# A change to a kernel

A Trainium2 kernel in raw Bass. Each change is traced through the code before it is run; then its result is given, and at the end why.

## The inputs

From the reference program:

~~~python
kernel_name = 'mk_adaln_ffn_d1_seqx_r4_e3c43f'
~~~

The reference program's inputs, by name, type and shape:

~~~text
x: float32 [16, 256, 512]
cond_2048: float32 [16, 512]
L0_cond_W_emb: float32 [512, 1024]
L0_cond_b_emb: float32 [1024]
L0_cond_g_norm: float32 [512]
L0_cond_W_qkv: float32 [512, 1536]
L0_cond_g_q: float32 [32]
L0_cond_g_k: float32 [32]
L0_cond_W_out: float32 [512, 512]
L0_ffn_w_fc: float32 [2048, 512]
L0_ffn_w_proj: float32 [512, 2048]
~~~

## The kernel

This version passes the check below. Parts that the changes do not touch are left out, as marked.

~~~python
from contextlib import ExitStack
import concourse.bass as bass
from concourse import mybir
F32 = mybir.dt.float32
F32R = mybir.dt.float32r
F16 = mybir.dt.float16
BF16 = mybir.dt.bfloat16
ACT = mybir.ActivationFunctionType
ALU = mybir.AluOpType
AX = mybir.AxisListType.X
P = 128
B, N, D = 16, 256, 512
HEADS = 16
DH = D // HEADS
F = 4 * D
TT = N // P
KT = D // P
FT = F // P
HPG = P // DH
GROUPS = HEADS // HPG
QKV_W = 3 * D
EPS = 1e-6
LOGIT_SCALE = DH ** -0.5
UNITS = FT // 2
VW = DH + 1
MROW = 3 * DH
STACK_ROWS = MROW + 1
ROW_COPIES = 4
LO_Q, HI_Q, HI_K, LO_K = range(4)
V_SCALE = 16.0
WO_SCALE = 16.0
XN_SCALE = 16.0
Y_SCALE = V_SCALE * WO_SCALE
PIECES = [(0, 0), (0, 1), (1, 0), (1, 1)]
MAX_AFTER_PART = [(), (0, 1), (2, 3), (4, 5)]
MAX_AFTER_UNIT = [(6, 7), (8, 9), (10, 11), (12, 13), (14, 15), (), (), ()]
MAX_TURN_UNIT = 5
BEHIND = 2
QKV = [[("qkv", n, k) for k in range(KT)] for n in range(4)]
V = [[("v", t, k) for k in range(KT)] for t in range(TT)]
PROJ0, PROJ1 = [[("proj", t, e) for e in range(UNITS)] for t in range(TT)]
EARLY = 2
FILLER = [QKV[1][0:2], QKV[1][2:4], PROJ1[0:2], PROJ1[2:3],
          QKV[2][0:2], QKV[2][2:3], QKV[2][3:4] + PROJ1[3:4], PROJ1[4:5],
          QKV[3][0:2], QKV[3][2:4], PROJ1[5:6], PROJ1[6:7],
          V[0][0:2], V[0][2:3], V[0][3:4] + PROJ1[7:8], PROJ0[0:EARLY]]
END = V[1][0:1] + [HEADS - 2] + V[1][1:2] + [HEADS - 1] + V[1][2:4]
SQUARE_AT = {0: 0, 2: 1, 7: 2, 10: 3}
NORM_AT = {3: 0, 5: 1, 10: 2, 12: 3}
TURN_AT = {4: ("piece", 0), 5: ("stats", 0), 6: ("heads", 0), 7: ("piece", 1), 8: ("rms", 0),
           10: ("heads", 1), 11: ("piece", 2), 13: ("piece", 3), 14: ("heads", 2)}
FOLD_AT, STAT_AT, OUT1_AT, RMS_AT = 2, 8, 15, 3
FC_AT = {0: (0, 1), 6: (2,), 7: (3,)}
ABS_AT = {8: 0, 10: 1, 12: 2, 14: 3}
def place(h):
    return h % HPG * GROUPS + h // HPG
def nth(b, per, k):
    return b * per + k
def tile_no(t):
    return TT - t
def live(b):
    return b is not None and not (isinstance(b, int) and b < 0)
def stages(i):
    if not isinstance(i, int):
        return i - 2, i - 1, i, i + 1, i + 2
    return tuple(b if 0 <= b < B else None for b in range(i - 2, i + 3))
def turn_uses(i):
    _, ffn, att, qkv, pre = stages(i)
    runs = {"y": ffn, "stats": ffn, "max": att, "heads": att, "piece": qkv, "rms": pre}
    uses = [("y", 0), ("y", 1), ("max", 0)] + [TURN_AT[slot] for slot in sorted(TURN_AT)] + [("heads", 3)]
    return [use for use in uses if runs[use[0]] is not None]
FULL = len(turn_uses(1))
def turn_base(i):
    if isinstance(i, int):
        return sum(len(turn_uses(j)) for j in range(-2, i))
    return (i - 1) * FULL + turn_base(1)
def turn(i, use):
    return turn_base(i) + turn_uses(i if isinstance(i, int) else 1).index(use)
def adaln_ffn_kernel(nc, x, xT, condT, w_emb, b_emb, g_norm, g_qk, w_qkv, w_out, w_fcT, w_projT, out):
    with ExitStack() as ctx:
        def sb(name, shape, dt=F32):
            return ctx.enter_context(nc.sbuf_tensor(name, shape, dt))
        def bank(name):
            return ctx.enter_context(nc.psum_tensor(name, [P, 512], F32))
        def sem(name):
            return ctx.enter_context(nc.semaphore(name))
        wq_hi = sb("wq_hi", [P, KT, QKV_W], F32R)
        wq_lo = sb("wq_lo", [P, KT, QKV_W], F32R)
        wo_hi = sb("wo_hi", [P, KT, D], F16)
        wo_lo = sb("wo_lo", [P, KT, D], F16)
# ... lines 91 to 95 left out
        half = sb("half", [P, HEADS])
# ... lines 97 to 101 left out
        mod_a = sb("mod_a", [P, KT, B])
        mod_s = sb("mod_s", [P, KT, B])
        cur_a = sb("cur_a", [P, KT])
        cur_s = sb("cur_s", [P, KT])
# ... lines 106 to 113 left out
        xT_sb = sb("xT_sb", [P, KT, N])
        xtok = sb("xtok", [P, TT, D])
        xres = sb("xres", [P, TT, D])
        junk = sb("junk", [P, D], BF16)
        ssx = sb("ssx", [P, TT])
        msx = sb("msx", [P, TT])
        rx = sb("rx", [P, TT])
        xn_hi = sb("xn_hi", [P, KT, N], F32R)
        xn_lo = sb("xn_lo", [P, KT, N], F32R)
# ... lines 123 to 138 left out
        oT_hi = sb("oT_hi", [P, GROUPS, N], F16)
        oT_lo = sb("oT_lo", [P, GROUPS, N], F16)
        bn = sb("bn", [P, TT, 6])
        mv = sb("mv", [P, TT, 2])
        var1 = sb("var1", [P, TT])
        rs1 = sb("rs1", [P, TT])
        nb1 = sb("nb1", [P, TT])
# ... lines 146 to 170 left out
        PROJ_ORDER = (3, 0, 1, 2)
        QB = [bank("QA"), bank("QB")]
        T = bank("T")
        SB = [bank("SA"), bank("SB")]
        PV = bank("PV")
        FB = [bank("F0"), bank("F1")]
# ... lines 177 to 181 left out
        ld_xT = sem("ld_xT")
        ld_xtok = sem("ld_xtok")
        ld_xres = sem("ld_xres")
        dma_m = sem("dma_m")
        dma_stk = [sem(f"dma_stk{j}") for j in range(HPG)]
        st_out = sem("st_out")
# ... lines 188 to 205 left out
        y_done = sem("y_done")
# ... lines 207 to 212 left out
        vproj_done = sem("vproj_done")
        turned = sem("turned")
        ssx_r = sem("ssx_r")
        xn1_r = sem("xn1_r")
# ... lines 217 to 220 left out
        xhi_r = sem("xhi_r")
# ... lines 222 to 228 left out
        mv_r = sem("mv_r")
        var1_r = sem("var1_r")
        nb1_r = sem("nb1_r")
        vlo_r = sem("vlo_r")
        max_r = sem("max_r")
        hlo_r = sem("hlo_r")
        cur_a_r = sem("cur_a_r")
        cur_s_r = sem("cur_s_r")
        msx_r = sem("msx_r")
        u_r = sem("u_r")
        xlo_r = sem("xlo_r")
# ... lines 240 to 250 left out
        out_r = sem("out_r")
        unturned = sem("unturned")
        rs1_r = sem("rs1_r")
        rx_r = sem("rx_r")
# ... lines 255 to 257 left out
        x_t = x.rearrange("b (t p) f -> b p t f", p=P)
        out_t = out.rearrange("b (t p) f -> b p t f", p=P)
# ... lines 260 to 274 left out
        def nothing():
            pass
        C_POOL = 5
        block = ctx.enter_context(nc.Block())
        @block.sync
        def _(sp):
# ... lines 281 to 285 left out
            def weights():
                for k in range(KT):
                    sp.dma_start(wq_raw[k], w_qkv[k * P:(k + 1) * P, :]).then_inc(ld_wq[k], 16)
                sp.dma_start(wo_raw.rearrange("p (k n) -> p k n", k=KT),
                             w_out.rearrange("(k p) n -> p k n", p=P)).then_inc(ld_wo, 16)
                for k in (2, 3, 0, 1):
                    if k < 2:
                        sp.wait_ge(wq_l, KT)
                    sp.dma_start(ffn_raw[0][k], w_fcT[k * P:(k + 1) * P, :]).then_inc(ld_ffn[k], 16)
            def proj_weights():
                for k in range(4):
                    sp.wait_ge(s_tern, k if k == 3 else min(k + 1, 2))
                    if k == 2:
                        sp.wait_ge(wo_h, 2)
                    sp.dma_start(ffn_raw[1][k].rearrange("p (k n) -> p k n", k=KT),
                                 w_projT[k * KT * P:(k + 1) * KT * P, :].rearrange("(k p) n -> p k n", p=P)
                                 ).then_inc(ld_ffn[k], 16)
            def iteration(i):
                late, ffn, att, qkv, pre = stages(i)
                if pre is not None:
                    if live(pre - 1):
                        sp.wait_ge(ssx_r, nth(pre - 1, TT, TT))
                    sp.dma_start(xtok[:, :, :], x_t[pre]).then_inc(ld_xtok, 16)
                    if live(pre - 1):
                        sp.wait_ge(xlo_r, nth(pre - 1, KT, KT))
                    sp.dma_start(xT_sb[:, :, :], xT[pre]).then_inc(ld_xT, 16)
                if late is not None:
                    sp.wait_ge(out_r, nth(late, TT, TT))
                    sp.dma_start(out_t[late], xres[:, :, :]).then_inc(st_out, 16)
                if ffn is not None:
                    if live(ffn - 1):
                        sp.wait_ge(st_out, nth(ffn - 1, 16, 16))
                    sp.dma_start(xres[:, :, :], x_t[ffn]).then_inc(ld_xres, 16)
                if att is not None:
                    sp.wait_ge(unturned, turn(i, ("max", 0)) + 1)
                    sp.dma_start(stk[MROW:MROW + 1, :, 0, :], mrow[0:HEADS, :]).then_inc(dma_m, 16)
                if isinstance(i, int) and i == 0:
                    proj_weights()
                if qkv is not None:
                    sp.wait_ge(unturned, turn(i, ("piece", 3)) + 1)
                    if att is not None:
                        sp.wait_ge(s_done, nth(att, HEADS, HEADS))
                    else:
                        sp.wait_ge(emb_done, 1)
                    for j in range(HPG):
                        src, dst = slice(DH * j, DH * j + DH), slice(GROUPS * j, GROUPS * j + GROUPS)
                        for w in range(2):
                            sp.dma_start(stk[0:DH, dst, w, :], qkT[src, :, HI_Q + w, :]).then_inc(dma_stk[j], 16)
                        for c, first in ((1, LO_Q), (2, HI_Q)):
                            sp.dma_start(stk[DH * c:DH * c + DH, dst, :, :], qkT[src, :, first:first + 3:2, :]
                                         ).then_inc(dma_stk[j], 16)
# ... lines 337 to 344 left out
            for i in range(B - 2, B + 2):
                iteration(i)
            sp.wait_ge(st_out, nth(B - 1, 16, 16))
        @block.gpsimd
        def _(pool):
            pool.memset(ident[:, :], 0.0).then_inc(c_id, 1)
            pool.wait_ge(c_id, 1)
            pool.affine_select(out=ident[:, :], in_=ident[:, :], compare_op=ALU.not_equal, fill=1.0, base=0,
                               pattern=[[-1, P]], channel_multiplier=1).then_inc(c_pool, 1)
            pool.memset(ones[:, :], 1.0).then_inc(c_pool, 1)
            pool.memset(ones16[:, :], 1.0).then_inc(c_pool, 1)
            pool.memset(half[:, :], -0.5).then_inc(c_pool, 1)
            pool.memset(v_hi[:, :, :, DH:VW], 1.0).then_inc(c_pool, 1)
            pool.wait_ge(c_pool, C_POOL)
            def iteration(i):
                late, ffn, att, qkv, pre = stages(i)
                if ffn is not None:
                    pool.wait_ge(var1_r, nth(ffn, 1, 1))
                    pool.tensor_tensor(rs1[:, :], var1[:, :], half[:, 0:TT], ALU.pow).then_inc(rs1_r, 1)
                if ffn is not None:
                    if live(ffn - 1):
                        pool.wait_ge(fold_r, nth(ffn - 1, 1, 1))
                    for n in range(1, UNITS):
                        for s, (src, ready) in enumerate(((hg, gelu_r), (hq, hsq_r))):
                            pool.wait_ge(ready, nth(ffn, UNITS, n + 1))
                            if n == 1:
                                a = src[:, 0, :]
                            else:
                                pool.wait_ge(sum_r, nth(ffn, 2 * (UNITS - 1), 2 * (n - 2) + s + 1))
                                a = acc[:, s, :]
                            pool.tensor_tensor(acc[:, s, :], a, src[:, n % 2, :], ALU.add).then_inc(sum_r, 1)
                for h in range(HEADS):
                    if h == RMS_AT and pre is not None:
                        pool.wait_ge(msx_r, nth(pre, 1, 1))
                        pool.tensor_tensor(rx[:, :], msx[:, :], half[:, 0:TT], ALU.pow).then_inc(rx_r, 1)
                    if h in SQUARE_AT and qkv is not None:
                        n = SQUARE_AT[h]
                        pool.wait_ge(msq_r, nth(qkv, 4, n + 1))
                        pool.tensor_tensor(rqk[:, n % 2, :], msq[:, n % 2, :], half[:, :], ALU.pow
                                           ).then_inc(rqk_r, 1)
                    if h == STAT_AT - 3 and ffn is not None:
                        pool.wait_ge(var2_r, nth(ffn, 2, 2))
                        pool.tensor_tensor(rs2[:, :], var2[:, :], half[:, 0:TT], ALU.pow).then_inc(rs2_r, 1)
            run(pool, iteration, nothing, nothing, nothing)
        @block.tensor
        def _(pe):
# ... lines 391 to 399 left out
            def weight_sums(w):
                pe.wait_ge(s_mod, 2 * KT)
                pe.wait_ge(s_abs, 4 * (w + 1))
                pe.matmul(FB[w][:, 0:4], ones[:, :], parts[:, w, :], start=True, stop=True).then_inc(s_tot, 1)
            def column_sums():
                weight_sums(1)
                pe.wait_ge(s_tern, 8)
                for k in range(FT):
                    mm = pe.matmul(FB[0][:, :], ones16[:, :], proj_t[:, k, :], start=(k == 0), stop=(k == FT - 1))
                mm.then_inc(s_cs, 1)
            def split_mm(dst, x_hi, x_lo, w_hi, w_lo, first, last):
                pe.matmul(dst, x_hi, w_hi, start=first, stop=False)
                pe.matmul(dst, x_hi, w_lo, start=False, stop=False)
                return pe.matmul(dst, x_lo, w_hi, start=False, stop=last)
            def qkv_mm(dst, t, n, k):
                return split_mm(dst, xn_hi[:, k, t * P:(t + 1) * P], xn_lo[:, k, t * P:(t + 1) * P],
                                wq_hi[:, k, n * D:(n + 1) * D], wq_lo[:, k, n * D:(n + 1) * D],
                                k == 0, k == KT - 1)
            def iteration(i):
                late, ffn, att, qkv, pre = stages(i)
                def open_turn(use):
                    before = turn(i, use)
                    if not (isinstance(before, int) and before == 0):
                        pe.wait_ge(unturned, before)
                def value_proj(t, k):
                    if k == 0:
                        pe.wait_ge(qkn_r, nth(qkv, 4, 3 + t))
                    mm = qkv_mm(QB[t][:, :], t, 2, k)
                    if k == KT - 1:
                        mm.then_inc(vproj_done, 1)
                def second(b, t, e):
                    if e == 0:
                        pe.wait_ge(gelu_r, nth(b, UNITS, UNITS))
                        pe.wait_ge(hlo_r, nth(b, UNITS, UNITS))
                    for k in range(2 * e, 2 * e + 2):
                        col = (k % 2) * N + t * P
                        pe.matmul(FB[t][:, :], hs[:, 0, k // 2, col:col + P], proj_t[:, k, :],
                                  start=(k == 0), stop=False)
                        mm = pe.matmul(FB[t][:, :], hs[:, 1, k // 2, col:col + P], proj_t[:, k, :],
                                       start=False, stop=(k == FT - 1))
                    if e == UNITS - 1:
                        mm.then_inc(proj_done, 1)
                def y_turn(t):
                    pe.wait_ge(xn1_r, nth(ffn, TT, t + 1))
                    open_turn(("y", t))
                    for k in range(KT):
                        mm = pe.transpose(T[:, k * P:(k + 1) * P], xn1[:, t, k * P:(k + 1) * P], ident[:, :])
                    mm.then_inc(turned, 1)
                def row_max(k):
                    if k % GROUPS == 0:
                        pe.wait_ge(dma_stk[k // GROUPS], nth(att, 16 * ROW_COPIES, 16 * ROW_COPIES))
                    if k < 2:
                        if live(att - 1):
                            pe.wait_ge(phi_r, nth(att - 1, HEADS, HEADS - 1 + k))
                    else:
                        pe.wait_ge(max_r, nth(att, HEADS, k - 1))
                    for t in range(TT):
                        mm = pe.matmul(SB[k % 2][:, t * N:(t + 1) * N], stk[0:MROW, k, 0, t * P:(t + 1) * P],
                                       stk[0:MROW, k, 1, :], start=True, stop=True)
                    mm.then_inc(max_done, 1)
                def scores(h):
                    if h == 0:
                        pe.wait_ge(dma_m, nth(att, 16, 16))
                    if h < 2:
                        pe.wait_ge(max_r, nth(att, HEADS, HEADS - 1 + h))
                    else:
                        pe.wait_ge(phi_r, nth(att, HEADS, h - 1))
                    for t in range(TT):
                        mm = pe.matmul(SB[h % 2][:, t * N:(t + 1) * N], stk[0:STACK_ROWS, place(h), 1, t * P:(t + 1) * P],
                                       stk[0:STACK_ROWS, place(h), 0, :], start=True, stop=True)
                    mm.then_inc(s_done, 1)
# ... lines 471 to 486 left out
                def heads_turn(g):
                    pe.wait_ge(o_r, nth(att, GROUPS, g + 1))
                    open_turn(("heads", g))
                    for t in range(TT):
                        mm = pe.transpose(T[:, t * P:(t + 1) * P], o_sb[:, g % 2, t, :], ident[:, :])
                    mm.then_inc(turned, 1)
                def between(item):
                    kind, n, c = item
                    if kind == "qkv" and qkv is not None:
# ... lines 496 to 500 left out
                        if c == 0:
# ... lines 502 to 505 left out
                            elif live(qkv - 1):
                                pe.wait_ge(vlo_r, nth(qkv - 1, TT, n + 1))
                        mm = qkv_mm(QB[n % 2][:, :], t, w, c)
                        if c == KT - 1:
# ... lines 510 to 516 left out
                if ffn is not None:
                    pe.wait_ge(unturned, turn_base(i) - 1)
                    if isinstance(ffn, int) and ffn == 0:
                        pe.wait_ge(wo_h, 2)
                    for ks in (range(KT - 1), (KT - 1,)):
                        for t in range(TT):
                            if ks[0] == KT - 1 and t == 0:
                                pe.wait_ge(unturned, turn_base(i))
                            if ks[0] == 0:
                                if att is not None:
                                    pe.wait_ge(vlo_r, nth(att, TT, t + 1))
                                else:
                                    pe.wait_ge(xn1_r, nth(ffn - 1, TT, t + 1))
                            for k in ks:
                                mm = split_mm(QB[t][:, :], oT_hi[:, k, t * P:(t + 1) * P],
                                              oT_lo[:, k, t * P:(t + 1) * P],
                                              wo_hi[:, k, :], wo_lo[:, k, :], k == 0, k == KT - 1)
                            if ks[0] == KT - 1:
                                mm.then_inc(y_done, 1)
                for c in range(4):
                    if late is not None:
                        for e in range(max(2 * c, EARLY), 2 * c + 2):
                            second(late, 0, e)
                    if ffn is not None and c >= 2:
                        y_turn(c - 2)
                    if att is not None:
                        for k in MAX_AFTER_PART[c]:
                            row_max(k)
                for n in range(UNITS):
                    if ffn is not None:
                        if n == 0:
                            pe.wait_ge(unturned, turn(i, ("y", 1)) + 1)
                        if n >= 2:
                            pe.wait_ge(gelu_r, nth(ffn, UNITS, n - 1))
                        elif late is not None:
                            pe.wait_ge(res_r, nth(late, TT, n + 1))
                        elif n == 1:
                            pe.wait_ge(s_cs, 2)
# ... lines 555 to 612 left out
        def _(act):
            def qkv_weights():
                for k in range(KT):
                    act.wait_ge(ld_wq[k], 16)
                    act.activation(wq_hi[:, k, :], wq_raw[k], ACT.Identity).then_inc(wq_h, 1)
            def magnitudes(w, k):
                n = 4 * w + ((k + 2) % 4 if w == 0 else k)
                act.wait_ge(ld_ffn[k], 16 * (w + 1))
                if n:
                    act.wait_ge(s_abs, n)
                act.activation(acc[:, :, :].rearrange("p s n -> p (s n)").bitcast(BF16), ffn_raw[w][k], ACT.Abs,
                               accum_out=parts[:, w, k:k + 1]).then_inc(s_abs, 1)
            def weights():
                act.wait_ge(wo_i, KT)
                act.activation(wo_hi[:, :, :].rearrange("p k n -> p (k n)"), wo_raw, ACT.Identity,
                               scale=WO_SCALE).then_inc(wo_h, 1)
                for k in (2, 3, 0, 1):
                    magnitudes(0, k)
            def iteration(i):
                late, ffn, att, qkv, pre = stages(i)
                if qkv is not None:
                    act.wait_ge(cur_s_r, nth(qkv, 1, 1))
                    if live(qkv - 1):
                        act.wait_ge(vproj_done, nth(qkv - 1, TT, TT))
                    act.wait_ge(unturned, turn(i - 1, ("rms", 0)) + 1)
                    for k in range(KT):
                        act.activation(xn_hi[:, k, :], u[:, k, :], ACT.Identity, bias=cur_s[:, k:k + 1]
                                       ).then_inc(xhi_r, 1)
                if ffn is not None:
                    act.wait_ge(nb1_r, nth(ffn, 1, 1))
                    for t in range(TT):
                        act.wait_ge(y_done, nth(ffn, TT, t + 1))
                        act.activation(xn1[:, t, :], QB[t][:, :], ACT.Identity, bias=nb1[:, t:t + 1],
                                       scale=rs1[:, t:t + 1]).then_inc(xn1_r, 1)
                if ffn is not None:
                    for t in range(TT):
                        act.wait_ge(turned, turn(i, ("y", t)) + 1)
                        if live(ffn - 1) and t == 0:
                            act.wait_ge(fc_done, nth(ffn - 1, UNITS, UNITS))
                        act.activation(yT_hi[:, :, t * P:(t + 1) * P], T[:, :].rearrange("p (k n) -> p k n", k=KT),
                                       ACT.Copy).then_inc(yhi_r, 1)
                for n in range(UNITS):
                    if ffn is not None:
                        last = nth(ffn, UNITS, n - 1) if n >= 2 else None
                        act.wait_ge(fc_done, nth(ffn, UNITS, n + 1))
# ... lines 658 to 670 left out
                        if n >= 2:
                            act.wait_ge(sum_r, nth(ffn, 2 * (UNITS - 1), 2 * max(n - 2, 1)))
                        act.activation(hq[:, n % 2, :], hg[:, n % 2, :], ACT.Square).then_inc(hsq_r, 1)
                for h in range(HEADS):
                    if isinstance(i, int) and i == 0 and h in ABS_AT:
                        magnitudes(1, ABS_AT[h])
                    if h == RMS_AT and pre is not None:
                        act.wait_ge(ld_xtok, nth(pre, 16, 16))
                        if live(pre - 1):
                            act.wait_ge(msx_r, nth(pre - 1, 1, 1))
                        for t in range(TT):
                            if t or live(pre - 1):
                                act.wait_ge(ssx_r, nth(pre, TT, t) if t else nth(pre - 1, TT, TT))
                            act.activation(junk[:, :], xtok[:, t, :], ACT.Square, accum_out=ssx[:, t:t + 1]
                                           ).then_inc(ssx_r, 1)
                    if att is not None:
                        act.wait_ge(s_done, nth(att, HEADS, h + 1))
                        if h >= 2:
# ... lines 689 to 723 left out
            def value_hi(b, t):
                act.wait_ge(vproj_done, nth(b, TT, t + 1))
                if live(b - 1):
                    act.wait_ge(pv_done, nth(b - 1, HEADS, HEADS))
                act.activation(v_hi[:, t, :, 0:DH], QB[t][:, :].rearrange("p (h d) -> p h d", h=HEADS),
                               ACT.Copy, scale=V_SCALE).then_inc(vhi_r, 1)
            def heads_hi(i, att, g):
                act.wait_ge(turned, turn(i, ("heads", g)) + 1)
                if live(att - 1) and g == 0:
                    act.wait_ge(y_done, nth(att - 1, TT, TT))
                act.activation(oT_hi[:, g, :], T[:, 0:N], ACT.Copy).then_inc(ohi_r, 1)
# ... lines 735 to 737 left out
        def _(dve):
# ... lines 739 to 750 left out
            def qkv_weights():
                for k in range(KT):
                    dve.wait_ge(wq_h, k + 1)
                    dve.tensor_tensor(wq_lo[:, k, :], wq_raw[k], wq_hi[:, k, :].bitcast(F32), ALU.subtract
                                      ).then_inc(wq_l, 1)
                dve.wait_ge(emb_done, 1)
                dve.memset(stk[MROW:STACK_ROWS, :, 1, :], 1.0).then_inc(s_ones, 1)
            def ternary(w, k):
                done = 4 * w + (k if w == 0 else PROJ_ORDER.index(k))
                low = xn1[:, :, :].rearrange("p k n -> p (k n)").bitcast(F16)[:, 0:F]
                dst = fc_t[:, k, :] if w == 0 else proj_t[:, 4 * k:4 * k + 4, :].rearrange("p k n -> p (k n)")
                dve.wait_ge(ld_ffn[k], 16 * (w + 1))
                if done:
                    dve.wait_ge(s_tern, done)
                dve.tensor_scalar(low, ffn_raw[w][k], nthr[:, w:w + 1], None, ALU.is_lt).then_inc(s_lt, 1)
                dve.wait_ge(s_lt, done + 1)
                dve.scalar_tensor_tensor(dst, ffn_raw[w][k], thr[:, w:w + 1], low, ALU.is_gt, ALU.subtract
                                         ).then_inc(s_tern, 1)
            def magnitude(w):
                dve.wait_ge(s_tot, w + 1)
                dve.tensor_reduce(gam[:, w:w + 1], FB[w][:, 0:4], AX, ALU.add).then_inc(s_gam, 1)
                dve.wait_ge(s_gam, 2 * w + 1)
                dve.tensor_scalar(gam[:, w:w + 1], gam[:, w:w + 1], 1.0 / (D * F), None, ALU.mult
                                  ).then_inc(s_gam, 1)
                dve.wait_ge(s_gam, 2 * w + 2)
                dve.tensor_scalar(thr[:, w:w + 1], gam[:, w:w + 1], EPS, 0.5, ALU.add, ALU.mult
                                  ).then_inc(s_thr, 1)
                dve.wait_ge(s_thr, 2 * w + 1)
                dve.tensor_scalar(nthr[:, w:w + 1], thr[:, w:w + 1], -1.0, None, ALU.mult).then_inc(s_thr, 1)
                dve.wait_ge(s_thr, 2 * w + 2)
            def first_weights():
                dve.wait_ge(ld_wo, 16)
                for k in range(KT):
                    blk = wo_raw[:, k * D + k * P:k * D + (k + 1) * P]
                    dve.tensor_tensor(blk, blk, ident[:, :], ALU.add).then_inc(wo_i, 1)
                dve.wait_ge(wo_h, 1)
                dve.scalar_tensor_tensor(wo_lo[:, :, :].rearrange("p k n -> p (k n)"), wo_raw, WO_SCALE,
                                         wo_hi[:, :, :].rearrange("p k n -> p (k n)"), ALU.mult, ALU.subtract
                                         ).then_inc(wo_h, 1)
                magnitude(0)
            def last_weights():
                magnitude(1)
                for k in PROJ_ORDER:
                    ternary(1, k)
                dve.tensor_scalar(g_fc16[:, :], gam[:, 0:1], 1.0 / XN_SCALE, None, ALU.mult).then_inc(s_gam, 1)
                dve.reciprocal(g_inv[:, :], gam[:, 0:1]).then_inc(s_gam, 1)
                dve.scalar_tensor_tensor(g_both[:, :], gam[:, 0:1], -1.0, gam[:, 1:2], ALU.mult, ALU.mult
                                         ).then_inc(s_gam, 1)
                dve.wait_ge(s_cs, 1)
                dve.tensor_copy(colsum[:, :], FB[0][:, :]).then_inc(s_cs, 1)
                dve.wait_ge(s_cs, 2)
                dve.wait_ge(s_gam, 7)
            def value_lo(b, t):
                dve.wait_ge(vhi_r, nth(b, TT, t + 1))
                dve.scalar_tensor_tensor(v_lo[:, t, :, :], QB[t][:, :].rearrange("p (h d) -> p h d", h=HEADS), V_SCALE,
                                         v_hi[:, t, :, 0:DH], ALU.mult, ALU.subtract).then_inc(vlo_r, 1)
            def row_max(att, k):
                dve.wait_ge(max_done, nth(att, HEADS, k + 1))
                dve.tensor_reduce(rowmax[:, :, k:k + 1].rearrange("p t o -> p (t o)"),
                                  SB[k % 2][:, :].rearrange("p (t n) -> p t n", t=TT), AX, ALU.max
                                  ).then_inc(max_r, 1)
            def heads_out(att, g):
                dve.wait_ge(pv_done, nth(att, HEADS, HPG * (g + 1)))
                pv = PV[:, 0:TT * HPG * VW].rearrange("p (t j w) -> p t j w", t=TT, j=HPG)
                if g or live(att - 1):
                    dve.wait_ge(o_r, nth(att, GROUPS, g) if g else nth(att - 1, GROUPS, GROUPS))
                dve.reciprocal(rden[:, :, :], pv[:, :, :, DH]).then_inc(rden_r, 1)
                dve.wait_ge(rden_r, nth(att, GROUPS, g + 1))
                dve.tensor_tensor(o_sb[:, g % 2, :, :].rearrange("p t (j d) -> p t j d", j=HPG), pv[:, :, :, 0:DH],
                                  rden[:, :, :].unsqueeze(3).to_broadcast([P, TT, HPG, DH]), ALU.mult
                                  ).then_inc(o_r, 1)
            def heads_lo(att, g):
                dve.wait_ge(ohi_r, nth(att, GROUPS, g + 1))
                dve.tensor_tensor(oT_lo[:, g, :], T[:, 0:N], oT_hi[:, g, :], ALU.subtract).then_inc(unturned, 1)
            def result(b, t):
                dve.wait_ge(proj_done, nth(b, TT, tile_no(t)))
                if t:
                    dve.wait_ge(c_r, nth(b, 2, 2))
                    dve.wait_ge(ld_xres, nth(b, 16, 16))
                if t == 0 or live(b - 1):
                    dve.wait_ge(out_r, nth(b, TT, 1) if t == 0 else nth(b - 1, TT, TT))
                dve.scalar_tensor_tensor(res[:, :], colsum[:, :], c1[:, t:t + 1], FB[t][:, :],
                                         ALU.mult, ALU.subtract).then_inc(res_r, 1)
                dve.wait_ge(res_r, nth(b, TT, tile_no(t)))
                dve.scalar_tensor_tensor(xres[:, t, :], res[:, :], c2[:, t:t + 1], xres[:, t, :],
                                         ALU.mult, ALU.add).then_inc(out_r, 1)
            def iteration(i):
                late, ffn, att, qkv, pre = stages(i)
                if qkv is not None:
                    if live(qkv - 1):
                        dve.wait_ge(xlo_r, nth(qkv - 1, KT, KT))
                    dve.tensor_copy(cur_s[:, :], mod_s[:, :, bass.ds(qkv, 1)].rearrange("p k o -> p (k o)")
                                    ).then_inc(cur_s_r, 1)
                    dve.wait_ge(cur_s_r, nth(qkv, 1, 1))
                    for k in range(KT):
                        dve.wait_ge(xhi_r, nth(qkv, KT, k + 1))
                        dve.scalar_tensor_tensor(xn_lo[:, k, :], u[:, k, :], cur_s[:, k:k + 1],
                                                 xn_hi[:, k, :].bitcast(F32), ALU.add, ALU.subtract
                                                 ).then_inc(xlo_r, 1)
                if ffn is not None:
                    for t in range(TT):
                        dve.wait_ge(y_done, nth(ffn, TT, t + 1))
                        dve.bn_stats(bn[:, t, :], QB[t][:, :]).then_inc(bn_r, 1)
                    for t in range(TT):
                        dve.wait_ge(c_pool, C_POOL)
                        dve.wait_ge(bn_r, nth(ffn, TT, t + 1))
                        dve.bn_aggr(mv[:, t, :], bn[:, t, :]).then_inc(mv_r, 1)
                    dve.wait_ge(mv_r, nth(ffn, TT, TT))
                    dve.tensor_scalar(var1[:, :], mv[:, :, 1], 1.0 / XN_SCALE ** 2, EPS * (Y_SCALE / XN_SCALE) ** 2,
                                      ALU.mult, ALU.add).then_inc(var1_r, 1)
                if ffn is not None:
                    dve.wait_ge(rs1_r, nth(ffn, 1, 1))
                    dve.scalar_tensor_tensor(nb1[:, :], mv[:, :, 0], -1.0, rs1[:, :], ALU.mult, ALU.mult
                                             ).then_inc(nb1_r, 1)
                for c in range(4):
                    if att is not None:
                        for k in MAX_AFTER_PART[c]:
                            row_max(att, k)
                    if ffn is not None and c >= 2:
                        half_y = slice((c - 2) * P, (c - 1) * P)
                        dve.wait_ge(yhi_r, nth(ffn, TT, c - 1))
                        dve.tensor_tensor(yT_lo[:, :, half_y], T[:, :].rearrange("p (k n) -> p k n", k=KT),
                                          yT_hi[:, :, half_y], ALU.subtract).then_inc(unturned, 1)
                if late is not None:
                    result(late, 0)
                for n in range(UNITS):
                    if isinstance(i, int) and i == 0:
# ... lines 878 to 882 left out
                    if ffn is not None:
                        dve.wait_ge(hhi_r, nth(ffn, UNITS, n + 1))
                        dve.scalar_tensor_tensor(hs[:, 1, n, :], hg[:, n % 2, :], g_inv[:, 0:1], hs[:, 0, n, :],
                                                 ALU.mult, ALU.subtract).then_inc(hlo_r, 1)
                    if n == MAX_TURN_UNIT and att is not None:
                        dve.wait_ge(turned, turn(i, ("max", 0)) + 1)
                        if live(att - 1):
                            dve.wait_ge(dma_m, nth(att - 1, 16, 16))
                        dve.tensor_scalar(mrow[0:HEADS, :], T[0:HEADS, 0:N], -1.0, None, ALU.mult
                                          ).then_inc(unturned, 1)
                for h in range(HEADS):
                    if att is not None:
                        dve.wait_ge(phi_r, nth(att, HEADS, h + 1))
                        if h > BEHIND or live(att - 1):
                            dve.wait_ge(pv_done, nth(att, HEADS, h - BEHIND) if h > BEHIND else
                                        nth(att - 1, HEADS, HEADS))
                        dve.tensor_tensor(p_lo[:, h % (BEHIND + 1), :, :], p32[:, h % 2, :, :], p_hi[:, h % (BEHIND + 1), :, :],
                                          ALU.subtract).then_inc(plo_r, 1)
                    if h == RMS_AT and pre is not None:
                        if live(pre - 1):
                            dve.wait_ge(xlo_r, nth(pre - 1, KT, KT))
                        dve.tensor_copy(cur_a[:, :], mod_a[:, :, bass.ds(pre, 1)].rearrange("p k o -> p (k o)")
                                        ).then_inc(cur_a_r, 1)
                        dve.wait_ge(ssx_r, nth(pre, TT, TT))
                        dve.tensor_scalar(msx[:, :], ssx[:, :], 1.0 / D, EPS, ALU.mult, ALU.add).then_inc(msx_r, 1)
                    if h in SQUARE_AT and qkv is not None:
                        n = SQUARE_AT[h]
                        dve.wait_ge(qsq_r, nth(qkv, 4, n + 1))
                        if n >= 2 or live(qkv - 1):
                            dve.wait_ge(msq_r, nth(qkv, 4, n - 1) if n >= 2 else nth(qkv - 1, 4, 3 + n))
                        dve.tensor_reduce(ssq[:, n % 2, :], sq[:, n % 2, :].rearrange("p (h d) -> p h d", h=HEADS),
                                          AX, ALU.add).then_inc(ssq_r, 1)
                        dve.wait_ge(ssq_r, nth(qkv, 4, n + 1))
                        dve.tensor_scalar(msq[:, n % 2, :], ssq[:, n % 2, :], 1.0 / DH, EPS, ALU.mult, ALU.add
# ... lines 917 to 977 left out
def kernel(x, cond_2048, L0_cond_W_emb, L0_cond_b_emb, L0_cond_g_norm, L0_cond_W_qkv, L0_cond_g_q, L0_cond_g_k,
# ... lines 979 to 983 left out
    def columns(v):
        return np.asarray(v).reshape(-1, P).T
    inputs = {
# ... lines 987 to 992 left out
        "g_qk": np.stack([np.tile(np.asarray(g), HPG) for g in (L0_cond_g_q, L0_cond_g_k)], axis=1),
# ... lines 994 to 1000 left out
    args = [nc.dram_tensor(k, a.shape, mybir.dt.from_np(a.dtype), kind="ExternalInput").ap()
            for k, a in arrays.items()]
    out = nc.dram_tensor("out", (B, N, D), F32, kind="ExternalOutput").ap()
# ... lines 1004 to 1007 left out
~~~

## The check

Each version is built for the chip and then run in the instruction-level simulator with its race detector on. The run must end, and the outputs must be finite and agree with the reference within bounds. A version can fail by a data race, a semaphore race, a deadlock, NaN or inf, wrong values, a read of memory that it has not written, or a refusal by the build. The simulator fills memory that was never written with NaN and refuses most reads of bytes that still belong to an earlier tile. The race detector takes semaphore waits and drains, with what follows from them, as order. Queue order serves between TensorE's matmuls and transposes, except in the row-tile case below; on another engine it does not order a compute instruction's write after an earlier compute instruction's read, whatever the distance. It also counts as data races, when nothing orders them, two engines on one PSUM bank and 32-partition quadrant, reads included; two matmuls from different row tiles of one tiling mode into one bank and quadrant; and two Pool instructions in which different Q7 cores both read or both write the same 16 partitions, the cores being counted from each operand's start partition. A wait on an engine's compute instruction covers its earlier compute instructions. Most reads of SBUF or PSUM bytes last written under another tensor's name are refused, padding included.

## Change 1, to the kernel above

~~~diff
--- before.py
+++ after.py
@@ -32,24 +32,24 @@
 XN_SCALE = 16.0
 Y_SCALE = V_SCALE * WO_SCALE
 PIECES = [(0, 0), (0, 1), (1, 0), (1, 1)]
-MAX_AFTER_PART = [(), (0, 1), (2, 3), (4, 5)]
-MAX_AFTER_UNIT = [(6, 7), (8, 9), (10, 11), (12, 13), (14, 15), (), (), ()]
-MAX_TURN_UNIT = 5
+MAX_AFTER_PART = [(), (), (0, 1), (2, 3)]
+MAX_AFTER_UNIT = [(4, 5), (6, 7), (8, 9), (10, 11), (12, 13), (14, 15), (), ()]
+MAX_TURN_UNIT, XLO_UNIT = 6, 5
 BEHIND = 2
 QKV = [[("qkv", n, k) for k in range(KT)] for n in range(4)]
 V = [[("v", t, k) for k in range(KT)] for t in range(TT)]
 PROJ0, PROJ1 = [[("proj", t, e) for e in range(UNITS)] for t in range(TT)]
-EARLY = 2
-FILLER = [QKV[1][0:2], QKV[1][2:4], PROJ1[0:2], PROJ1[2:3],
-          QKV[2][0:2], QKV[2][2:3], QKV[2][3:4] + PROJ1[3:4], PROJ1[4:5],
-          QKV[3][0:2], QKV[3][2:4], PROJ1[5:6], PROJ1[6:7],
-          V[0][0:2], V[0][2:3], V[0][3:4] + PROJ1[7:8], PROJ0[0:EARLY]]
+EARLY = 4
+FILLER = [QKV[1][0:2], QKV[1][2:4], PROJ1[0:2], PROJ1[2:4],
+          QKV[2][0:2], QKV[2][2:3], QKV[2][3:4] + PROJ1[4:5], PROJ1[5:6],
+          QKV[3][0:2], QKV[3][2:4], PROJ1[6:7], PROJ1[7:8],
+          V[0][0:2], PROJ0[0:2], V[0][2:3] + PROJ0[2:3], V[0][3:4] + PROJ0[3:4]]
 END = V[1][0:1] + [HEADS - 2] + V[1][1:2] + [HEADS - 1] + V[1][2:4]
 SQUARE_AT = {0: 0, 2: 1, 7: 2, 10: 3}
 NORM_AT = {3: 0, 5: 1, 10: 2, 12: 3}
 TURN_AT = {4: ("piece", 0), 5: ("stats", 0), 6: ("heads", 0), 7: ("piece", 1), 8: ("rms", 0),
            10: ("heads", 1), 11: ("piece", 2), 13: ("piece", 3), 14: ("heads", 2)}
-FOLD_AT, STAT_AT, OUT1_AT, RMS_AT = 2, 8, 15, 3
+FOLD_AT, STAT_AT, OUT1_AT = 2, 8, 14
 FC_AT = {0: (0, 1), 6: (2,), 7: (3,)}
 ABS_AT = {8: 0, 10: 1, 12: 2, 14: 3}
 def place(h):
@@ -302,6 +302,13 @@
                                  ).then_inc(ld_ffn[k], 16)
             def iteration(i):
                 late, ffn, att, qkv, pre = stages(i)
+                if late is not None:
+                    sp.wait_ge(out_r, nth(late, TT, TT))
+                    sp.dma_start(out_t[late], xres[:, :, :]).then_inc(st_out, 16)
+                if ffn is not None:
+                    if live(ffn - 1):
+                        sp.wait_ge(st_out, nth(ffn - 1, 16, 16))
+                    sp.dma_start(xres[:, :, :], x_t[ffn]).then_inc(ld_xres, 16)
                 if pre is not None:
                     if live(pre - 1):
                         sp.wait_ge(ssx_r, nth(pre - 1, TT, TT))
@@ -309,13 +316,6 @@
                     if live(pre - 1):
                         sp.wait_ge(xlo_r, nth(pre - 1, KT, KT))
                     sp.dma_start(xT_sb[:, :, :], xT[pre]).then_inc(ld_xT, 16)
-                if late is not None:
-                    sp.wait_ge(out_r, nth(late, TT, TT))
-                    sp.dma_start(out_t[late], xres[:, :, :]).then_inc(st_out, 16)
-                if ffn is not None:
-                    if live(ffn - 1):
-                        sp.wait_ge(st_out, nth(ffn - 1, 16, 16))
-                    sp.dma_start(xres[:, :, :], x_t[ffn]).then_inc(ld_xres, 16)
                 if att is not None:
                     sp.wait_ge(unturned, turn(i, ("max", 0)) + 1)
                     sp.dma_start(stk[MROW:MROW + 1, :, 0, :], mrow[0:HEADS, :]).then_inc(dma_m, 16)
@@ -358,9 +358,14 @@
             pool.wait_ge(c_pool, C_POOL)
             def iteration(i):
                 late, ffn, att, qkv, pre = stages(i)
+                if pre is not None:
+                    pool.wait_ge(msx_r, nth(pre, 1, 1))
+                    pool.tensor_tensor(rx[:, :], msx[:, :], half[:, 0:TT], ALU.pow).then_inc(rx_r, 1)
                 if ffn is not None:
-                    pool.wait_ge(var1_r, nth(ffn, 1, 1))
-                    pool.tensor_tensor(rs1[:, :], var1[:, :], half[:, 0:TT], ALU.pow).then_inc(rs1_r, 1)
+                    for t in range(TT):
+                        pool.wait_ge(var1_r, nth(ffn, TT, t + 1))
+                        pool.tensor_tensor(rs1[:, t:t + 1], var1[:, t:t + 1], half[:, 0:1], ALU.pow
+                                           ).then_inc(rs1_r, 1)
                 if ffn is not None:
                     if live(ffn - 1):
                         pool.wait_ge(fold_r, nth(ffn - 1, 1, 1))
@@ -374,9 +379,6 @@
                                 a = acc[:, s, :]
                             pool.tensor_tensor(acc[:, s, :], a, src[:, n % 2, :], ALU.add).then_inc(sum_r, 1)
                 for h in range(HEADS):
-                    if h == RMS_AT and pre is not None:
-                        pool.wait_ge(msx_r, nth(pre, 1, 1))
-                        pool.tensor_tensor(rx[:, :], msx[:, :], half[:, 0:TT], ALU.pow).then_inc(rx_r, 1)
                     if h in SQUARE_AT and qkv is not None:
                         n = SQUARE_AT[h]
                         pool.wait_ge(msq_r, nth(qkv, 4, n + 1))
@@ -518,27 +520,26 @@
                     pe.wait_ge(unturned, turn_base(i) - 1)
                     if isinstance(ffn, int) and ffn == 0:
                         pe.wait_ge(wo_h, 2)
-                    for ks in (range(KT - 1), (KT - 1,)):
-                        for t in range(TT):
-                            if ks[0] == KT - 1 and t == 0:
-                                pe.wait_ge(unturned, turn_base(i))
-                            if ks[0] == 0:
-                                if att is not None:
-                                    pe.wait_ge(vlo_r, nth(att, TT, t + 1))
-                                else:
-                                    pe.wait_ge(xn1_r, nth(ffn - 1, TT, t + 1))
-                            for k in ks:
-                                mm = split_mm(QB[t][:, :], oT_hi[:, k, t * P:(t + 1) * P],
-                                              oT_lo[:, k, t * P:(t + 1) * P],
-                                              wo_hi[:, k, :], wo_lo[:, k, :], k == 0, k == KT - 1)
-                            if ks[0] == KT - 1:
-                                mm.then_inc(y_done, 1)
+                    for t, k in [(0, k) for k in range(KT - 1)] + [(1, 0), (0, KT - 1)] + [(1, k) for k in range(1, KT)]:
+                        if (t, k) == (0, KT - 1):
+                            pe.wait_ge(unturned, turn_base(i))
+                        if k == 0:
+                            if att is not None:
+                                pe.wait_ge(vlo_r, nth(att, TT, t + 1))
+                            else:
+                                pe.wait_ge(xn1_r, nth(ffn - 1, TT, t + 1))
+                        mm = split_mm(QB[t][:, :], oT_hi[:, k, t * P:(t + 1) * P], oT_lo[:, k, t * P:(t + 1) * P],
+                                      wo_hi[:, k, :], wo_lo[:, k, :], k == 0, k == KT - 1)
+                        if k == KT - 1:
+                            mm.then_inc(y_done, 1)
                 for c in range(4):
+                    if ffn is not None and c == 3:
+                        y_turn(1)
                     if late is not None:
                         for e in range(max(2 * c, EARLY), 2 * c + 2):
                             second(late, 0, e)
-                    if ffn is not None and c >= 2:
-                        y_turn(c - 2)
+                    if ffn is not None and c == 2:
+                        y_turn(0)
                     if att is not None:
                         for k in MAX_AFTER_PART[c]:
                             row_max(k)
@@ -630,18 +631,18 @@
                     magnitudes(0, k)
             def iteration(i):
                 late, ffn, att, qkv, pre = stages(i)
-                if qkv is not None:
-                    act.wait_ge(cur_s_r, nth(qkv, 1, 1))
-                    if live(qkv - 1):
-                        act.wait_ge(vproj_done, nth(qkv - 1, TT, TT))
-                    act.wait_ge(unturned, turn(i - 1, ("rms", 0)) + 1)
-                    for k in range(KT):
-                        act.activation(xn_hi[:, k, :], u[:, k, :], ACT.Identity, bias=cur_s[:, k:k + 1]
-                                       ).then_inc(xhi_r, 1)
+                if pre is not None:
+                    act.wait_ge(ld_xtok, nth(pre, 16, 16))
+                    if live(pre - 1):
+                        act.wait_ge(msx_r, nth(pre - 1, 1, 1))
+                    for t in range(TT):
+                        if t or live(pre - 1):
+                            act.wait_ge(ssx_r, nth(pre, TT, t) if t else nth(pre - 1, TT, TT))
+                        act.activation(junk[:, :], xtok[:, t, :], ACT.Square, accum_out=ssx[:, t:t + 1]
+                                       ).then_inc(ssx_r, 1)
                 if ffn is not None:
-                    act.wait_ge(nb1_r, nth(ffn, 1, 1))
                     for t in range(TT):
-                        act.wait_ge(y_done, nth(ffn, TT, t + 1))
+                        act.wait_ge(nb1_r, nth(ffn, TT, t + 1))
                         act.activation(xn1[:, t, :], QB[t][:, :], ACT.Identity, bias=nb1[:, t:t + 1],
                                        scale=rs1[:, t:t + 1]).then_inc(xn1_r, 1)
                 if ffn is not None:
@@ -651,6 +652,14 @@
                             act.wait_ge(fc_done, nth(ffn - 1, UNITS, UNITS))
                         act.activation(yT_hi[:, :, t * P:(t + 1) * P], T[:, :].rearrange("p (k n) -> p k n", k=KT),
                                        ACT.Copy).then_inc(yhi_r, 1)
+                if qkv is not None:
+                    act.wait_ge(cur_s_r, nth(qkv, 1, 1))
+                    if live(qkv - 1):
+                        act.wait_ge(vproj_done, nth(qkv - 1, TT, TT))
+                    act.wait_ge(unturned, turn(i - 1, ("rms", 0)) + 1)
+                    for k in range(KT):
+                        act.activation(xn_hi[:, k, :], u[:, k, :], ACT.Identity, bias=cur_s[:, k:k + 1]
+                                       ).then_inc(xhi_r, 1)
                 for n in range(UNITS):
                     if ffn is not None:
                         last = nth(ffn, UNITS, n - 1) if n >= 2 else None
@@ -674,15 +683,6 @@
                 for h in range(HEADS):
                     if isinstance(i, int) and i == 0 and h in ABS_AT:
                         magnitudes(1, ABS_AT[h])
-                    if h == RMS_AT and pre is not None:
-                        act.wait_ge(ld_xtok, nth(pre, 16, 16))
-                        if live(pre - 1):
-                            act.wait_ge(msx_r, nth(pre - 1, 1, 1))
-                        for t in range(TT):
-                            if t or live(pre - 1):
-                                act.wait_ge(ssx_r, nth(pre, TT, t) if t else nth(pre - 1, TT, TT))
-                            act.activation(junk[:, :], xtok[:, t, :], ACT.Square, accum_out=ssx[:, t:t + 1]
-                                           ).then_inc(ssx_r, 1)
                     if att is not None:
                         act.wait_ge(s_done, nth(att, HEADS, h + 1))
                         if h >= 2:
@@ -841,36 +841,35 @@
                         dve.wait_ge(xlo_r, nth(qkv - 1, KT, KT))
                     dve.tensor_copy(cur_s[:, :], mod_s[:, :, bass.ds(qkv, 1)].rearrange("p k o -> p (k o)")
                                     ).then_inc(cur_s_r, 1)
-                    dve.wait_ge(cur_s_r, nth(qkv, 1, 1))
-                    for k in range(KT):
-                        dve.wait_ge(xhi_r, nth(qkv, KT, k + 1))
-                        dve.scalar_tensor_tensor(xn_lo[:, k, :], u[:, k, :], cur_s[:, k:k + 1],
-                                                 xn_hi[:, k, :].bitcast(F32), ALU.add, ALU.subtract
-                                                 ).then_inc(xlo_r, 1)
+                if pre is not None:
+                    if live(pre - 1):
+                        dve.wait_ge(unturned, turn(i - 1, ("rms", 0)) + 1)
+                    dve.tensor_copy(cur_a[:, :], mod_a[:, :, bass.ds(pre, 1)].rearrange("p k o -> p (k o)")
+                                    ).then_inc(cur_a_r, 1)
+                    dve.wait_ge(ssx_r, nth(pre, TT, TT))
+                    dve.tensor_scalar(msx[:, :], ssx[:, :], 1.0 / D, EPS, ALU.mult, ALU.add).then_inc(msx_r, 1)
                 if ffn is not None:
                     for t in range(TT):
                         dve.wait_ge(y_done, nth(ffn, TT, t + 1))
                         dve.bn_stats(bn[:, t, :], QB[t][:, :]).then_inc(bn_r, 1)
-                    for t in range(TT):
                         dve.wait_ge(c_pool, C_POOL)
                         dve.wait_ge(bn_r, nth(ffn, TT, t + 1))
                         dve.bn_aggr(mv[:, t, :], bn[:, t, :]).then_inc(mv_r, 1)
-                    dve.wait_ge(mv_r, nth(ffn, TT, TT))
-                    dve.tensor_scalar(var1[:, :], mv[:, :, 1], 1.0 / XN_SCALE ** 2, EPS * (Y_SCALE / XN_SCALE) ** 2,
-                                      ALU.mult, ALU.add).then_inc(var1_r, 1)
-                if ffn is not None:
-                    dve.wait_ge(rs1_r, nth(ffn, 1, 1))
-                    dve.scalar_tensor_tensor(nb1[:, :], mv[:, :, 0], -1.0, rs1[:, :], ALU.mult, ALU.mult
-                                             ).then_inc(nb1_r, 1)
+                        dve.wait_ge(mv_r, nth(ffn, TT, t + 1))
+                        dve.tensor_scalar(var1[:, t:t + 1], mv[:, t, 1:2], 1.0 / XN_SCALE ** 2,
+                                          EPS * (Y_SCALE / XN_SCALE) ** 2, ALU.mult, ALU.add).then_inc(var1_r, 1)
+                        dve.wait_ge(rs1_r, nth(ffn, TT, t + 1))
+                        dve.scalar_tensor_tensor(nb1[:, t:t + 1], mv[:, t, 0:1], -1.0, rs1[:, t:t + 1],
+                                                 ALU.mult, ALU.mult).then_inc(nb1_r, 1)
                 for c in range(4):
-                    if att is not None:
-                        for k in MAX_AFTER_PART[c]:
-                            row_max(att, k)
                     if ffn is not None and c >= 2:
                         half_y = slice((c - 2) * P, (c - 1) * P)
                         dve.wait_ge(yhi_r, nth(ffn, TT, c - 1))
                         dve.tensor_tensor(yT_lo[:, :, half_y], T[:, :].rearrange("p (k n) -> p k n", k=KT),
                                           yT_hi[:, :, half_y], ALU.subtract).then_inc(unturned, 1)
+                    if att is not None:
+                        for k in MAX_AFTER_PART[c]:
+                            row_max(att, k)
                 if late is not None:
                     result(late, 0)
                 for n in range(UNITS):
@@ -884,6 +883,13 @@
                         dve.wait_ge(hhi_r, nth(ffn, UNITS, n + 1))
                         dve.scalar_tensor_tensor(hs[:, 1, n, :], hg[:, n % 2, :], g_inv[:, 0:1], hs[:, 0, n, :],
                                                  ALU.mult, ALU.subtract).then_inc(hlo_r, 1)
+                    if n == XLO_UNIT and qkv is not None:
+                        dve.wait_ge(cur_s_r, nth(qkv, 1, 1))
+                        for k in range(KT):
+                            dve.wait_ge(xhi_r, nth(qkv, KT, k + 1))
+                            dve.scalar_tensor_tensor(xn_lo[:, k, :], u[:, k, :], cur_s[:, k:k + 1],
+                                                     xn_hi[:, k, :].bitcast(F32), ALU.add, ALU.subtract
+                                                     ).then_inc(xlo_r, 1)
                     if n == MAX_TURN_UNIT and att is not None:
                         dve.wait_ge(turned, turn(i, ("max", 0)) + 1)
                         if live(att - 1):
@@ -898,13 +904,6 @@
                                         nth(att - 1, HEADS, HEADS))
                         dve.tensor_tensor(p_lo[:, h % (BEHIND + 1), :, :], p32[:, h % 2, :, :], p_hi[:, h % (BEHIND + 1), :, :],
                                           ALU.subtract).then_inc(plo_r, 1)
-                    if h == RMS_AT and pre is not None:
-                        if live(pre - 1):
-                            dve.wait_ge(xlo_r, nth(pre - 1, KT, KT))
-                        dve.tensor_copy(cur_a[:, :], mod_a[:, :, bass.ds(pre, 1)].rearrange("p k o -> p (k o)")
-                                        ).then_inc(cur_a_r, 1)
-                        dve.wait_ge(ssx_r, nth(pre, TT, TT))
-                        dve.tensor_scalar(msx[:, :], ssx[:, :], 1.0 / D, EPS, ALU.mult, ALU.add).then_inc(msx_r, 1)
                     if h in SQUARE_AT and qkv is not None:
                         n = SQUARE_AT[h]
                         dve.wait_ge(qsq_r, nth(qkv, 4, n + 1))
~~~

### Trace

1. Hunks in order.
- Constants: `MAX_AFTER_PART` and `MAX_AFTER_UNIT` delay the row maxima (banks SA/SB). `MAX_TURN_UNIT` goes 5 to 6, and `XLO_UNIT` = 5 is new. `EARLY` goes 2 to 4, `FILLER` is regrouped (FB banks, QB), `OUT1_AT` goes 15 to 14, and `RMS_AT` goes away.
- SP: the `out_t[late]` store and the `xres` load move ahead of the `xtok` and `xT_sb` loads. Semaphores: out_r, st_out, ld_xres, ssx_r, ld_xtok, xlo_r, ld_xT.
- Pool: the `rx` pow moves to the head of the iteration; `rs1` is done per column, so rs1_r and var1_r count TT per batch.
- PE: in the y projection, (1,0) goes before (0,KT-1); `y_turn(1)` goes before the c = 3 `second` calls.
- ACT: the Square into `ssx` moves to the front, `xn_hi` moves behind `yT_hi`, and xn1 waits on nb1_r per tile.
- DVE: `xn_lo` moves to unit 5; `cur_a` and `msx` move to the front; the bn chain is per tile; `yT_lo` goes before `row_max`.

2. Constants. Parts c = 2 and 3 hold k 0 to 3, and units 0 to 5 hold 4 to 15, so all sixteen maxima stay, and the last pair is at unit 5, ahead of the DVE turn at 6. `FILLER` still holds PROJ1[0:8], in order, and now PROJ0[0:4]. With EARLY = 4, `range(max(2 * c, EARLY), 2 * c + 2)` is empty at c = 0 and 1, gives 4,5 at c = 2 and 6,7 at c = 3. All eight chunks of tile 0 are issued once. PE's own fill and max-turn slots lie in left-out lines.

3. Per-tile bn chain. Is `var1` column t ready for Pool, and `nb1` for ACT? Tile 0 of batch 0: bn_r 1, mv_r 1, var1_r 1, Pool raises rs1_r to 1, DVE writes nb1, nb1_r 1. Tile 1: each reaches 2. Batch 1 asks for 3 and 4. `nth(ffn, TT, t + 1)` agrees on each producer and consumer. DVE reads QB[t] through `bn_stats` before ACT reads the same bank, since `act.wait_ge(nb1_r, nth(ffn, TT, t + 1))` follows that read. When DVE takes QB[1], ACT is on QB[0], a different bank. Closed for that bank pair.

4. Reuse of `rs1` and `nb1`. Could batch 1 overwrite what batch 0's xn1 still reads? DVE reaches it after `y_done` of batch 1, which PE issues after the y turns of batch 0, and those waited on xn1_r. Pool's write of rs1 follows var1_r, incremented after DVE's earlier nb1. Ordered.

5. PE order in the y projection. Tile 1's k = 0 now precedes tile 0's last k. The list holds all eight (t, k) pairs, each tile's k ascending, with start at 0 and stop at 3, and the two tiles own different banks. The `vlo_r` wait still precedes each tile's k = 0. For `y_turn(1)`, `open_turn` asks for the y-0 `unturned`, which DVE gives at c = 2 before any row maximum. No cycle there.

6. `cur_a` and `cur_s`. `cur_a` now waits for the preceding rms turn through `unturned`; its reader is in left-out lines. `cur_s` is overwritten only after `xlo_r` of qkv-1, whose producer waited on xhi_r, so both old readers are done.

7. The moved Square and the moved SP store have to be traced together. On SP, iteration i now begins:
`sp.wait_ge(out_r, nth(late, TT, TT))`, and only afterwards `sp.dma_start(xtok[:, :, :], x_t[pre]).then_inc(ld_xtok, 16)`.
On ACT, iteration i begins with `act.wait_ge(ld_xtok, nth(pre, 16, 16))`, then the Squares that raise ssx_r.
On DVE, iteration i reaches `dve.wait_ge(ssx_r, nth(pre, TT, TT))` ahead of the ffn block and ahead of `result(late, 0)`.
Question: who raises out_r to the value SP needs? `result` does, once per tile, with `tile_no(t) = TT - t`: tile 1 first, tile 0 second.

8. Early trips. i = -2: stages give pre = 0 only; SP loads at once, ACT squares, DVE passes. i = -1: pre = 1. i = 0: pre = 2, with no late. i = 1: ffn = 0, pre = 3, late is None; the new xres load has no st_out wait, since `live(-1)` is false. These trips meet no wait on out_r.

9. Trip i = 2: late = 0, pre = 4. Batch 0's tile 1 result belongs to trip 1's heads (`OUT1_AT`; its call is in left-out lines), giving out_r = 1.
- SP needs out_r >= 0*2 + 2 = 2 before it may issue the xtok load of batch 4.
- ACT needs ld_xtok >= 4*16 + 16 = 80. Loads 0 to 3 have given 64. It stops there.
- DVE needs ssx_r >= 4*2 + 2 = 10. Batches 0 to 3 have given 8. It stops before `result(0, 0)`.
- The second out_r increment of batch 0 is in `result(0, 0)`, which stands after that stop on DVE's queue.
So SP waits on DVE, DVE on ACT and ACT on SP.

10. Can anything break the ring? The Trainium skill's page on PSUM says the VectorE and ScalarE queues are strict FIFO, so `result(late, 0)` cannot pass the blocked wait. SP's wait likewise precedes its DMA in its own stream. The only printed xtok load is the one behind the store. The loop driver `run` is left out, but every engine gets the same `iteration` order. Before the change the load came ahead of the out_r wait, and the Square was in the head loop after `result(late, 0)`; either placement alone would have kept the ring open.

11. Remaining places, briefly. `xn_lo` at unit 5 feeds the QKV matmuls, whose waits are in left-out lines. Pool's `rx` waits msx_r, also blocked at i = 2. Early `PROJ0` writes to FB[0] start behind `gelu_r` of the last unit; other FB[0] readers are not followed here.

12. Weighing. The ring of step 9 depends on no timing: it closes at the first trip with both late and pre. The traced chains in the trips before it show no race or bad operand. The forecast is a hang, with SP at out_r, ACT at ld_xtok and DVE at ssx_r.

Verdict before the run: it deadlocks (chance of passing: 3 in 100).

### Result

The version deadlocked.

~~~text
DeadlockException: Deadlock detected!
simulate(): machine quiescent with 10 timeline(s) still parked — deadlock:
  Core 0: ACT waits for SP, SP waits for DVE, DVE waits for ACT.
  The program has branches, so an instruction said to be still to come may never run.
  Core 0: ACT is stuck at I-5487 (EventSemaphore, just before kernel.py:641): ld_xtok (Sem112) is 64 and must be >= 80. SP I-155 (DMACopy, kernel.py:315) would add 16, but comes 2 instructions after I-151, where SP is stuck; 1 more instruction would add to it.
  Core 0: SP is stuck at I-151 (DMACopy, kernel.py:307): out_r (Sem183) is 1 and must be >= 2. DVE I-7100 (TensorScalarPtr, kernel.py:835) would add 1, but comes 19 instructions after I-7065, where DVE is stuck; 10 more instructions would add to it.
  Core 0: DVE is stuck at I-7065 (TensorScalarPtr, kernel.py:850): ssx_r (Sem147) is 8 and must be >= 10. ACT I-5488 (Activation, kernel.py:641) would add 1, but comes 1 instruction after I-5487, where ACT is stuck; 3 more instructions would add to it.
  Core 0: PE is stuck at I-2052 (EventSemaphore, just before kernel.py:448): xn1_r (Sem148) is 2 and must be >= 3. ACT I-5492 (Activation, kernel.py:646) would add 1, but comes 3 instructions after 
~~~

## Trying a fix

Step 9 found this ring: ACT holds at `ld_xtok` 64 of 80, SP at `out_r` 1 of 2, and DVE at `ssx_r` 8 of 10. Only the xtok load must precede SP's `out_r` wait; the store and xres load can stay ahead of the xT load.

~~~diff
--- before.py
+++ after.py
@@ -303,4 +303,8 @@
             def iteration(i):
                 late, ffn, att, qkv, pre = stages(i)
+                if pre is not None:
+                    if live(pre - 1):
+                        sp.wait_ge(ssx_r, nth(pre - 1, TT, TT))
+                    sp.dma_start(xtok[:, :, :], x_t[pre]).then_inc(ld_xtok, 16)
                 if late is not None:
                     sp.wait_ge(out_r, nth(late, TT, TT))
@@ -311,7 +315,4 @@
                     sp.dma_start(xres[:, :, :], x_t[ffn]).then_inc(ld_xres, 16)
                 if pre is not None:
-                    if live(pre - 1):
-                        sp.wait_ge(ssx_r, nth(pre - 1, TT, TT))
-                    sp.dma_start(xtok[:, :, :], x_t[pre]).then_inc(ld_xtok, 16)
                     if live(pre - 1):
                         sp.wait_ge(xlo_r, nth(pre - 1, KT, KT))
~~~

At i = 2 the xtok load waits only for `ssx_r` 8, which batch 3 already gave. ACT then squares, DVE passes and `result(0, 0)` raises `out_r` to 2. The xtok reuse wait and all counts stay the same. The xT load still follows `xlo_r`, raised at unit 5 before the max turn. The remaining risk is a hidden second fault in left-out PE lines around the moved `xn_lo` or the early PROJ0 chunks. Chance of passing: 85 in 100.

The patched version passed the check.

The run confirms that restoring the xtok load ahead of `out_r` cures the ring; it was not run on a chip. It gives up one part of the SP reorder: that load again precedes the store and the xres load, which still precede the xT load. "Only the xtok load must precede" holds while the Squares stay in front. Moving the Squares, `msx` and `rx` back to the head loop is another place to mend, untested. The risk in left-out PE lines did not show.

## Why change 1 failed

The deciding rule is that a stream does not pass its own blocked wait. The message shows it for these three streams, and the Trainium skill's page on PSUM adds that the ScalarE and VectorE queues are strict FIFO. Before the change the xtok load stood ahead of SP's store wait, and the Squares and `msx` stood after `result(late, 0)`. A chip would hang too, since the skill's page on debugging hangs lists unsatisfiable semaphore waits as a cause (not run).

The trace in hindsight. Step 9 decided it, with step 7 setting out the three waits. Recounted, the stages in step 8 and the counts in steps 2 and 3 hold as well. Step 5 is wrong that tile 1's k = 0 "now" precedes tile 0's last k: the old loop over `range(KT - 1)` already put tile 1's k = 0 to 2 there, and the change moves k = 1 and 2 behind it. Its count of the pairs and the order within each tile hold. Step 10's "either placement alone" holds for the Squares only if `msx` and `rx` go back to the head loop with them: with `msx` left in front, DVE would wait on ssx_r ahead of work that ACT needs before it reaches the Squares. Step 9's placing of batch 0's tile 1 result in the heads of trip 1 rested on a left-out call, and the message bears out its count. Step 10's reliance on the left-out `run` is settled by the ring that the message prints. The readers of `cur_a` and FB[0], left open in steps 6 and 11, were not settled by the deadlock. The patched version keeps the new `cur_a` place and `EARLY` = 4, and it passed the check.

To carry over. When a load, its consumer and a store change places on several in-order queues, write out, for each trip in which the set of live stages differs, the waits that each queue meets in order. A producer may stand behind a wait, but the waits, followed from each to its producer and to the waits ahead of that producer, must close no ring.
